# fp16 high/low pair of the transposed normalised input: split before transposing, and transpose by DMA instead of from PSUM

A Trainium2 kernel in raw Bass, reviewed for correctness before it was run.

## The reference

~~~python
import numpy as np
import jax
import jax.numpy as jnp
def _softmax(x, axis=-1):
    return jax.nn.softmax(x, axis=axis)
def _gelu(x):
    return jax.nn.gelu(x, approximate=True)
def _silu(x):
    return jax.nn.silu(x)
def _sigmoid(x):
    return jax.nn.sigmoid(x)
def _layernorm(x, axis=-1, eps=1e-05):
    m = jnp.mean(x, axis=axis, keepdims=True)
    v = jnp.var(x, axis=axis, keepdims=True)
    return (x - m) / jnp.sqrt(v + eps)
def _scatter_add(tgt, idx, src, axis=0):
    return tgt.at[idx].add(src)
def _segment_sum(src, seg, n):
    return jax.ops.segment_sum(src, seg, n)
kernel_name = 'mk_recurrent_d1_jaxref_r4_da2846'
def setup_inputs(seed: int=0):
    np.random.seed(seed)
    _w = jnp.asarray
    def _L0_attn_setup():
        import jax, jax.numpy as jnp
        import numpy as np
        D_IN = 512
        D_OUT = 512
        NUM_HEADS = 16
        HEAD_DIM = D_OUT // NUM_HEADS
        BLOCK_SIZE = 512
        BATCH = 4
        key = jax.random.key(seed)
        k_x, k_q, k_k, k_v, k_o = jax.random.split(key, 5)
        scale = 1.0 / np.sqrt(D_IN)
        return {'x': jax.random.normal(k_x, (BATCH, BLOCK_SIZE, D_IN), dtype=jnp.float32), 'Wq': jax.random.normal(k_q, (D_OUT, D_IN), dtype=jnp.float32) * scale, 'Wk': jax.random.normal(k_k, (D_OUT, D_IN), dtype=jnp.float32) * scale, 'Wv': jax.random.normal(k_v, (D_OUT, D_IN), dtype=jnp.float32) * scale, 'Wo': jax.random.normal(k_o, (D_OUT, D_OUT), dtype=jnp.float32) * scale}
    _L0_attn_in = _L0_attn_setup()
    def _L0_ffn_setup():
        import jax, jax.numpy as jnp
        import numpy as np
        B, S, D, H = (4, 512, 512, 2048)
        def fwht(x):
            orig_shape = x.shape
            n = orig_shape[-1]
            x = x.reshape(-1, n)
            h = 1
            while h < n:
                xb = x.reshape(-1, n // (2 * h), 2, h)
                a = xb[:, :, 0, :]
                b = xb[:, :, 1, :]
                x = jnp.stack([a + b, a - b], axis=2).reshape(-1, n)
                h *= 2
            scale = jnp.asarray(1.0 / np.sqrt(n), dtype=x.dtype)
            return (x * scale).reshape(orig_shape)
        key = jax.random.key(seed)
        kx, k1, k2, k3 = jax.random.split(key, 4)
        x = jax.random.normal(kx, (B, S, D), dtype=jnp.float32)
        W1 = jax.random.normal(k1, (H, D), dtype=jnp.float32) * (1.0 / np.sqrt(D))
        W2 = jax.random.normal(k2, (D, H), dtype=jnp.float32) * (1.0 / np.sqrt(H))
        W3 = jax.random.normal(k3, (H, D), dtype=jnp.float32) * (1.0 / np.sqrt(D))
        return {'x': x, 'W1': W1, 'W2': W2, 'W3': W3}
    _L0_ffn_in = _L0_ffn_setup()
    _d = {'L0_attn_x': _L0_attn_in['x'], 'L0_attn_Wq': _L0_attn_in['Wq'], 'L0_attn_Wk': _L0_attn_in['Wk'], 'L0_attn_Wv': _L0_attn_in['Wv'], 'L0_attn_Wo': _L0_attn_in['Wo'], 'L0_ffn_W1': _L0_ffn_in['W1'], 'L0_ffn_W2': _L0_ffn_in['W2'], 'L0_ffn_W3': _L0_ffn_in['W3']}
    _x0 = _d['L0_attn_x']
    _d['L0_attn_x'] = jax.random.normal(jax.random.fold_in(jax.random.key(seed), 1), (2, 1024, 512), dtype=_x0.dtype)
    del _x0
    return _d
def reference(L0_attn_x, L0_attn_Wq, L0_attn_Wk, L0_attn_Wv, L0_attn_Wo, L0_ffn_W1, L0_ffn_W2, L0_ffn_W3):
    def _L0_attn_ref(x, Wq, Wk, Wv, Wo):
        import jax, jax.numpy as jnp
        import numpy as np
        D_IN = 512
        D_OUT = 512
        NUM_HEADS = 16
        HEAD_DIM = D_OUT // NUM_HEADS
        BLOCK_SIZE = 512
        BATCH = 4
        b, t, _ = x.shape
        def proj(W):
            return (x @ W.T).reshape(b, t, NUM_HEADS, HEAD_DIM).transpose(0, 2, 1, 3)
        q, k, v = (proj(Wq), proj(Wk), proj(Wv))
        scores = jnp.einsum('bhqd,bhkd->bhqk', q, k) / jnp.sqrt(jnp.float32(HEAD_DIM))
        causal = jnp.triu(jnp.ones((t, t), dtype=bool), k=1)
        scores = jnp.where(causal, -jnp.inf, scores)
        attn = jax.nn.softmax(scores, axis=-1)
        ctx = jnp.einsum('bhqk,bhkd->bhqd', attn, v)
        ctx = ctx.transpose(0, 2, 1, 3).reshape(b, t, D_OUT)
        return ctx @ Wo.T
    def _L0_ffn_ref(x, W1, W2, W3):
        import jax, jax.numpy as jnp
        import numpy as np
        B, S, D, H = (4, 512, 512, 2048)
        def fwht(x):
            orig_shape = x.shape
            n = orig_shape[-1]
            x = x.reshape(-1, n)
            h = 1
            while h < n:
                xb = x.reshape(-1, n // (2 * h), 2, h)
                a = xb[:, :, 0, :]
                b = xb[:, :, 1, :]
                x = jnp.stack([a + b, a - b], axis=2).reshape(-1, n)
                h *= 2
            scale = jnp.asarray(1.0 / np.sqrt(n), dtype=x.dtype)
            return (x * scale).reshape(orig_shape)
        up_gate = jnp.einsum('bsd,hd->bsh', x, W1)
        up_lin = jnp.einsum('bsd,hd->bsh', x, W3)
        hidden = jax.nn.silu(up_gate) * up_lin
        hidden = fwht(hidden)
        out = jnp.einsum('bsh,dh->bsd', hidden, W2)
        return out
    x = L0_attn_x
    xn = _layernorm(x, axis=-1)
    s = _L0_attn_ref(xn, L0_attn_Wq, L0_attn_Wk, L0_attn_Wv, L0_attn_Wo)
    g = _silu(_L0_ffn_ref(xn, L0_ffn_W1, L0_ffn_W2, L0_ffn_W3))
    x = x + s * g
    return x
_drawn_inputs = setup_inputs
def setup_inputs(seed=0):
    import zlib
    import numpy as np
    out = dict(_drawn_inputs(seed))
    spreads = {}
    factors = {}
    for name, (base, spread) in spreads.items():
        noise = np.random.default_rng([zlib.crc32(name.encode()), seed]).standard_normal(out[name].shape)
        drawn = base * np.exp(spread * noise) if base else spread * noise
        out[name] = jnp.asarray(drawn.astype(out[name].dtype))
    for name, factor in factors.items():
        out[name] = (out[name] * factor).astype(out[name].dtype)
    return out
~~~

## The kernel before

This version passed the check below.

Parts that the change does not touch are left out, as marked.

~~~python
import concourse.bass as bass
from concourse import mybir
from contextlib import ExitStack
import itertools
F32 = mybir.dt.float32
F32R = mybir.dt.float32r
F16 = mybir.dt.float16
BF16 = mybir.dt.bfloat16
ALU = mybir.AluOpType
ACT = mybir.ActivationFunctionType
AX = mybir.AxisListType
P = 128
B, S, D = 2, 1024, 512
HID = 2048
NH, DH = 16, 32
KT = D // P
JT = HID // P
NT = S // P
W = 512
NC = S // W
TPC = W // P
SCALE = float(DH) ** -0.5
EPS = 1e-5
ONES_AFTER = [3, 4, 5]
X_TOP = 2048.0
W2_SCALE = 0.5 * float(HID) ** -0.5
MASKED = -1e38
VC = 66
VN = 2 * DH + 1
STACK = 3 * DH
STACK_LOADS = 3 * 16
QK_STORES = 2 * 16
STEPS = [(c, k) for c in range(NC) for k in range(TPC * (c + 1))]
NS = len(STEPS)
MAX_ORDER = [7, 0, 5, 1, 6, 2, 4, 3]
NE = 4
SLOTS = NH * NS
DRAIN = 6
CT_AT = 0
FFN_PRE = 8
MAX_AT = [-3, -2, -1, 0, 1, 3, 4, 5]
FIRST_MAX_AT = [None, None, 0, 1, 2, 3, 4, 5]
MT_AT = 7
MASK_ON_DVE = (6, 7)
V_TOP = 1024.0
WV_TOP = 32.0
V_BACK = 1.0 / (X_TOP * WV_TOP)
LOWEST = -3e38
CTX_AT = [7, 10, 15]
COPY_AT = [8, 4]
SQUARES_AT = 11
SCALE_AT, HIGH_AT = [1, 2], [2, 3]
WO_AT = [1, 2, 7, 9]
WV_ABS_AFTER = {5: (0, 1), 6: (2, 3)}
BOUND_AFTER = 9
WV_AT = {10: (0, 1), 11: (2, 3)}
MAX_BEFORE = {1: [0], 2: [1, 2], 3: [3, 4], 4: [5, 6], 5: [7]}
MT_BEFORE = 7
NB = 4
GROUPS = 4
LAST_SLAB_AT = 4
GMM = 3 * KT
FFN_SHARE = [4, 5, 4, 3, 5, 3, 4, 4, 4, 3, 5, 4]
X_PARTS = [(0, 1), (1, 2), (2, 3), (3, 4), (4, 6), (6, 8)]
XT_AFTER = {4: (4,), 5: (5,), 6: (6, 7)}
X16_AFTER = {2: (0,), 3: (1,), 4: (2, 3), 7: (6, 7), 8: (4,), 9: (5,)}
X16_ORDER = [t for g in sorted(X16_AFTER) for t in X16_AFTER[g]]
SCAN_AFTER = {10: (1,), 13: (2, 3)}
SQUARES_AFTER = {8: (0,), 13: (1,)}
SQUARES_OF_V = {4: (2,), 5: (3,)}
SCAN_FIRST, SCAN_GROUP = 4, 2
SPLIT_WK_AFTER, ROOT_AFTER = 1, 2
BUSY_FIRST, BUSY_LAST = 42, 6
STATS_AT = [(0, 1), (1, 1)]
NORM_AT = [(1, 0), (2, 0)]
FFN_ALL = NH * GROUPS * GMM
# ... lines 77 to 84 left out
def build(nc, x, wq, wk, wv, wo, w1w3, w2, hadamard, out):
    qk_parts = nc.dram_tensor("qk_parts", [4, D, S], F32R, kind="Internal").ap()
    w2b_dram = nc.dram_tensor("w2_butterflied", [JT, P, D], F32, kind="Internal").ap()
    g_dram = nc.dram_tensor("w2_transformed", [2, P, JT, D], F32R, kind="Internal").ap()
    ctx = ExitStack()
    with ctx:
        def sb(name, shape, dt, stack=ctx):
            return stack.enter_context(nc.sbuf_tensor(name, shape, dt))
        def bank(name, banks=1):
            return ctx.enter_context(nc.psum_tensor(name, [P, banks, W], F32))
        def sem(name):
            return ctx.enter_context(nc.semaphore(name))
# ... lines 97 to 127 left out
        with ExitStack() as r:
# ... lines 129 to 134 left out
            sb("room_after_p", [P, 4 * KT * S - 2 * sum(widths)], F16, r)
            w13_hi0 = sb("w13_hi0", [P, 2, D], F16, r)
            w13_lo0 = sb("w13_lo0", [P, 2, D], F16, r)
            mx = [sb(f"mx{i}", [P, NT], F32, r) for i in range(2)]
            m_hi = sb("m_hi", [NT, P], F32R, r)
# ... lines 140 to 143 left out
            sb("room_before_x", [P, 2 * D - 2 * NT - 3 * P - W - 2 * JT], F32, r)
            x16_hi = sb("x16_hi", [P, KT, S], F16, r)
            x16_lo = sb("x16_lo", [P, KT, S], F16, r)
            vparts = sb("vparts", [P, NT, NH, VC], F16, r)
            with ExitStack() as q:
                qk_hi = [sb(f"qk_hi{i}", [P, W], F32R, q) for i in range(NB)]
                qk_lo = [*(sb(f"qk_lo{i}", [P, W], F32R, q) for i in range(NB - 1)), qk_lo3]
                had = sb("had", [P, P], F32, q)
            w13_hi = [w13_hi0, sb("w13_hi1", [P, 2, D], F16, r)]
            w13_lo = [w13_lo0, sb("w13_lo1", [P, 2, D], F16, r)]
            expd = [*stage, sb("expd3", [P, W], F32, r)]
            scan = sb("scan", [P, 2, D], F32, r)
            sb("room_before_o", [P, 5 * P], F32, r)
            o_sb = [sb(f"o_sb{i}", [P, TPC, VN], F32, r) for i in range(NC)]
            rden = [sb(f"rden{i}", [P, TPC], F32, r) for i in range(NC)]
            qk_st.insert(0, sb("qk_st0", [P, 2, S], F32R, r))
        q_st = [t[:, 0, :] for t in qk_st]
        k_st = [t[:, 1, :] for t in qk_st]
        g_hi, g_lo = [sb("g_hi0", [P, JT // 2, D], F32R)], [sb("g_lo0", [P, JT // 2, D], F32R)]
        ct_hi = [sb(f"ct_hi{i}", [P, KT, P], F32R) for i in range(2)]
        ct_lo = [sb(f"ct_lo{i}", [P, KT, P], F32R) for i in range(2)]
        g_hi.append(sb("g_hi1", [P, JT // 2, D], F32R))
        g_lo.append(sb("g_lo1", [P, JT // 2, D], F32R))
        h_hi = [sb(f"h_hi{i}", [P, JT // 2, P], F32R) for i in range(2)]
        h_lo = [sb(f"h_lo{i}", [P, JT // 2, P], F32R) for i in (1, 0)][::-1]
        x_in = [sb(f"x_in{i}", [P, D], F32) for i in range(2)]
        y = [sb(f"y{i}", [P, D], F32) for i in range(2)]
        F = [bank("f0"), bank("f1")]
        SB = [bank("s0"), bank("s1")]
        M = bank("m", 2)
        X = bank("xs")
        O = bank("o")
# ... lines 176 to 182 left out
        stats_done, mv_done, var_done, sqrt_done, newton = (
            sem(n) for n in ("stats_done", "mv_done", "var_done", "sqrt_done", "newton"))
        xn_done, xt_ps, xt_hi_done, xt_lo_done = (
            sem(n) for n in ("xn_done", "xt_ps", "xt_hi_done", "xt_lo_done"))
        proj_ps, proj_hi_done, proj_lo_done = (sem(n) for n in ("proj_ps", "proj_hi_done", "proj_lo_done"))
        wv_in, wv_abs, bound_ps, v_scale_step, unscale_ps, unscale_done = (
# ... lines 189 to 191 left out
        qk_stored = [sem(f"qk_stored{i}") for i in range(NB)]
        wht_loaded = [sem(f"wht_loaded{i}") for i in range(2)]
        wht_step, wht_stored = sem("wht_step"), sem("wht_stored")
        ones_ready, ssq_ready = sem("ones_ready"), sem("ssq_ready")
        stack_in = [sem(f"stack_in{i}") for i in range(3)]
        max_ps, max_done, mt_ps, m_hi_done, m_lo_done, m_in = (
            sem(n) for n in ("max_ps", "max_done", "mt_ps", "m_hi_done", "m_lo_done", "m_in"))
        scores_ps, exp_done, mask_done, p_hi_done, p_lo_done, pv_done = (
            sem(n) for n in ("scores_ps", "exp_done", "mask_done", "p_hi_done", "p_lo_done", "pv_done"))
        max_begun, mask_begun = sem("max_begun"), sem("mask_begun")
        o_copied, rden_done, sum_done, ctx_done = (
            sem(n) for n in ("o_copied", "rden_done", "sum_done", "ctx_done"))
        x16_hi_done, x16_lo_done = sem("x16_hi_done"), sem("x16_lo_done")
        w13_scaled, w13_sum, w13_sum_ps, w13_scale_step, scan_in = sem("w13_scaled"), sem("w13_sum"), sem("w13_sum_ps"), sem("w13_scale_step"), [sem(f"scan_in{i}") for i in range(3)]
        w13_in, w13_hi_done, w13_lo_done = sem("w13_in"), sem("w13_hi_done"), sem("w13_lo_done")
        ffn_ps, tanh_done, gate_done, hidden_done = (
            sem(n) for n in ("ffn_ps", "tanh_done", "gate_done", "hidden_done"))
        ct_ps, ct_hi_done, ct_lo_done, attn_ps, attn_done = (
            sem(n) for n in ("ct_ps", "ct_hi_done", "ct_lo_done", "attn_ps", "attn_done"))
        w2_hi, w2_lo = ([v[:].rearrange("p k c -> p (k c)")[:, i * D:(i + 1) * D] for i in range(2)]
                        for v in (h_hi[1], h_lo[1]))
        had_ready, w2_hi_done, w2_lo_done = sem("had_ready"), sem("w2_hi_done"), sem("w2_lo_done")
        had_ps, g_hi_done, g_lo_done, g_stored = (
            sem(n) for n in ("had_ps", "g_hi_done", "g_lo_done", "g_stored"))
        g_in = [sem(f"g_in{i}") for i in range(2)]
# ... lines 217 to 222 left out
        y_done = [sem(f"y_done{i}") for i in range(2)]
        y_stored = [sem(f"y_stored{i}") for i in range(2)]
        block = ctx.enter_context(nc.Block())
        NQ = 2 * KT
# ... lines 227 to 237 left out
        ENGINES = 5
# ... lines 239 to 241 left out
        QK_GROUPS = ([(c, m, o) for c in range(NC - 1) for m in range(2) for o in range(KT)]
                     + [(NC - 1, m, o) for o in range(KT) for m in range(2)])
        NQK = len(QK_GROUPS)
        NG = NQK + NT
        FIRST_HEAD_GROUP = NQK - 2 * KT + 1
        FIRST_STACK = FIRST_HEAD_GROUP + 2
        def group_bank(g):
            return (F[0], O if g < NQK else SB[0], X if g < NQK else O, F[1])[g % 4][:, 0, :]
        def xt_bank(t):
            return (SB[0][:, 0, :], SB[1][:, 0, :], M[:, 0, :], M[:, 1, :])[t % 4]
        def w13_sum_bank(n):
            return X[:, 0, W - len(scan_groups[n]):W]
        scan_groups = [range(1), range(1, SCAN_FIRST)] + [range(t, t + SCAN_GROUP) for t in range(SCAN_FIRST, NH, SCAN_GROUP)]
        SUM_PLAN = {-1: 1, **{scan_groups[n][-1] - SCAN_FIRST + 1: n for n in range(2, len(scan_groups))}}
        def scan_tile(t):
            if t < SCAN_FIRST:
                return (w13[:], stages[:, 0:2, :], wv_raw[:, 0:2, :], wv_raw[:, 2:4, :])[t]
            return scan[:]
        def tiles_of(n):
            return slice(scan_groups[n][0], scan_groups[n][-1] + 1)
        def scale_steps(t):
            return 5 * next(n + 1 for n, tiles in enumerate(scan_groups) if t in tiles)
        def x16_no(b, t):
            return b * NT + X16_ORDER.index(t) + 1
        def score_cols(c, k):
            need, end = max(c * W, k * P), (c + 1) * W
            return min(need, end - 2 * P), need, end
        def max_parts(t):
            half = (t + 1) * P // 2
            if t >= TPC:
                return M[:].rearrange("p b w -> p (b w)")[:, W - half:W + half], [(0, half), (half, 2 * half)]
            return X[:, 0, 0:(t + 1) * P], [(0, (t + 1) * P)]
        def masked_by_matmul(n, t):
            return 0 < n < NH and t not in MASK_ON_DVE
        def ct_bank(t):
            return (X[:, 0, :], M[:, 1, :])[t] if t < 2 else SB[t % 2][:, 0, :]
        def had_bank(a):
            return (X, O)[a % 2][:, 0, :]
        def diagonal(s):
            c, k = STEPS[s]
            return k - c * TPC if k >= c * TPC else None
        def stacks_loaded(n):
            b, j = divmod(n, NH)
            return (b * len(range(j % 3, NH, 3)) + j // 3 + 1) * STACK_LOADS
        def load_stack(sp, n):
            for part, of in enumerate((slice(0, 3, 2), slice(0, 4, 3), slice(1, 3))):
                sp.dma_start(qk_st[n % NH % 3][part * DH:(part + 1) * DH].bitcast(F32),
                             qk_parts[of, n % NH * DH:(n % NH + 1) * DH, :].rearrange("w d s -> d w s").bitcast(F32)
# ... lines 290 to 296 left out
        MAX_PLAN = {}
# ... lines 298 to 301 left out
        CTX_PLAN = {}
# ... lines 303 to 305 left out
        MT_PLAN = {NS * (j - 1) + MT_AT: j for j in range(1, NH)}
        WO_PLAN = {SLOTS - NS + at: kt for kt, at in enumerate(WO_AT)}
        GROUP_PLAN = {}
# ... lines 309 to 313 left out
        def _(sp):
# ... lines 315 to 320 left out
            def load_first(b):
                xv = x[b].rearrange("(t p) d -> p t d", p=P)
                def load_part(i):
                    at = slice(*X_PARTS[i])
                    sp.dma_start(xb[:, at, :], xv[:, at, :]).then_inc(x_loaded[i], 16)
                for i in range(TPC):
                    load_part(i)
# ... lines 328 to 343 left out
            SLABS = {9: (store_slab, 0), 12: (load_slab, 2), 15: (store_slab, 1)}
            def project(b):
# ... lines 346 to 352 left out
                for g, (c, m, o) in enumerate(QK_GROUPS):
                    sp.wait_ge(proj_lo_done, b * NG + g + 1)
                    for part, src in enumerate((qk_hi, qk_lo)):
                        sp.dma_start(qk_parts[2 * m + part, o * P:(o + 1) * P, c * W:(c + 1) * W].bitcast(F32),
                                     src[g % NB][:].bitcast(F32)).then_inc(qk_stored[g % NB], 16)
                    if b == 0 and g in SLABS:
                        step, slab = SLABS[g]
                        step(slab)
                    if b == 0:
                        for t in SCAN_AFTER.get(g, ()):
                            scan_w13(t)
                    if g == KT:
                        load_w13(b * NH)
                    if g == FIRST_STACK:
                        for i in range(NB):
                            sp.wait_ge(qk_stored[i], (b * (NQK // NB) + (FIRST_HEAD_GROUP - i) // NB + 1) * QK_STORES)
                        if b > 0:
                            for i in range(2):
                                sp.wait_ge(y_stored[i], 1 + b * (NT // 2) * 16)
                        load_stack(sp, b * NH)
                        load_stack(sp, b * NH + 1)
                for i in range(NB):
                    sp.wait_ge(qk_stored[i], (b + 1) * (NQK // NB) * QK_STORES)
                load_w13(b * NH + 1)
                store_maxima(b * NH)
            def scan_w13(t):
                if t > SCAN_FIRST:
                    sp.wait_ge(w13_sum, t)
                elif t == 1:
                    sp.wait_ge(split_lo, NQ)
                elif t == 2:
                    sp.wait_ge(wv_lo_done, KT)
                sp.dma_start(scan_tile(t), w1w3[t]).then_inc(scan_in[t % 3], 16)
            def load_w13(n):
                after(sp, w13_lo_done, 4 * n)
                after(sp, wo_lo_done, n // NH * KT)
                if n % NH == 0:
                    sp.wait_ge(split_lo, split_no(n // NH, 5))
# ... lines 391 to 428 left out
            def tail(b):
# ... lines 430 to 449 left out
                def store_y(tp, i):
                    sp.wait_ge(y_done[i], tp + (b * NT // 2 + 1))
                    sp.dma_start(out[b, bass.ds((tp * 2 + i) * P, P), :], y[i][:]).then_inc(y_stored[i], 16)
                sp.wait_ge(ctx_done, (b + 1) * NH * NC)
                load_x(0, 0)
# ... lines 455 to 467 left out
                if b + 1 == B:
                    for i in range(2):
                        sp.wait_ge(y_stored[i], 1 + (b + 1) * (NT // 2) * 16)
            load_first(0)
            load_slab(0)
# ... lines 473 to 479 left out
        def _(pool):
# ... lines 481 to 491 left out
            def slab_step(s, st, half, part):
# ... lines 493 to 513 left out
                else:
                    at = slice(part * h * P // 2, (part + 1) * h * P // 2)
                    o, a, c = dv[:, :, half, at], sv[:, :, 0, at], sv[:, :, 1, at]
                pool.tensor_tensor(o, a, c, ALU.subtract if half else ALU.add).then_inc(wht_step, 1)
            def transform_slab(s, stages=4):
                for st in range(stages):
# ... lines 520 to 571 left out
            for b in range(B):
# ... lines 573 to 575 left out
                if b == 0:
                    pool.memset(ones_r[:].bitcast(F32), 1.0).then_inc(ones_ready, 1)
                    pool.memset(w13_ssq[:], 0.0).then_inc(ssq_ready, 1)
                    pool.wait_ge(xn_done, NT)
                    transform_slab(0)
                    transform_slab(1)
# ... lines 582 to 588 left out
        def _(act):
            def split_weight(b, i):
                act.wait_ge(weight_in[i % 5], weights_loaded(b, i))
                act.activation(w_hi[i // KT][:, i % KT, :], raw[i % 5], ACT.Copy).then_inc(split_hi, 1)
            def split_wv(b, kt):
                act.wait_ge(wv_scaled, b * KT + kt + 1)
                act.activation(wv_hi[:, kt, :], wv_raw[:, kt, :], ACT.Copy, scale=WV_TOP).then_inc(wv_hi_done, 1)
            def root(b, half):
                c = slice(half * TPC, (half + 1) * TPC)
                act.wait_ge(var_done, 2 * b + half + 1)
                act.activation(std[:, c], var[:, c], ACT.Sqrt).then_inc(sqrt_done, 1)
            def xt(b, t):
                act.wait_ge(xt_ps, b * NT + t + 1)
                if b > 0 and t == 0:
                    act.wait_ge(h_used[0], 1 + b * NT)
                act.activation(xt_hi[:, :, t * P:(t + 1) * P], xt_bank(t).rearrange("p (k c) -> p k c", k=KT),
                               ACT.Copy).then_inc(xt_hi_done, 1)
            def x16(b, t):
                act.wait_ge(xt_lo_done, b * NT + t + 1)
                act.activation(x16_hi[:, :, t * P:(t + 1) * P], xt_bank(t).rearrange("p (k c) -> p k c", k=KT),
                               ACT.Copy, scale=X_TOP).then_inc(x16_hi_done, 1)
            def project(b):
                def qk(g):
                    act.wait_ge(proj_ps, b * NG + g + 1)
                    if b > 0 or g >= NB:
                        act.wait_ge(qk_stored[g % NB], (b * NQK + g) // NB * QK_STORES)
                    act.activation(qk_hi[g % NB][:], group_bank(g), ACT.Copy,
                                   scale=SCALE if QK_GROUPS[g][1] == 0 else 1.0).then_inc(proj_hi_done, 1)
                if b == 0:
                    root(b, 0)
                    for i in range(KT - 1):
                        split_weight(b, i)
                    for t in range(TPC):
                        xt(b, t)
                    split_weight(b, KT - 1)
                for g in range(NQK):
# ... lines 625 to 628 left out
                    if b == 0 and g == ROOT_AFTER:
                        root(b, 1)
                    for t in XT_AFTER.get(g, ()):
                        xt(b, t)
                    if g - 1 in WV_AT:
# ... lines 634 to 640 left out
                if b == 0:
                    act.wait_ge(had_in, 16)
                    act.activation(had_r[:], had[:], ACT.Copy).then_inc(had_ready, 1)
                for t in range(NT):
                    g = NQK + t
                    act.wait_ge(proj_ps, b * NG + g + 1)
                    act.activation(vparts[:, t, :, DH:2 * DH], group_bank(g).rearrange("p (h d) -> p h d", h=NH),
                                   ACT.Copy, scale=V_BACK).then_inc(proj_hi_done, 1)
                    if t == 1:
                        for m in range(2):
# ... lines 651 to 685 left out
            def tanh(n, c):
# ... lines 687 to 691 left out
                after(act, w13_scale_step, scale_steps(n) if n < NH else 0)
                act.activation(hidden_part(n, c), F[0][:], ACT.Tanh, scale=w13_half[:, n % NH:n % NH + 1]).then_inc(tanh_done, 1)
            def w13_squares(n):
                if n == 0:
# ... lines 696 to 701 left out
            def w13_high(n, m):
                after(act, ffn_ps, (n - 1) * GROUPS)
                act.wait_ge(w13_scaled, 2 * n + m + 1)
                act.activation(w13_hi[n % 2][:, m, :], w13[:, m, :], ACT.Copy).then_inc(w13_hi_done, 1)
            def maxima_hi(n):
                act.wait_ge(mt_ps, n + 1)
                if n - 1 in SUM_PLAN:
                    act.wait_ge(w13_sum_ps, SUM_PLAN[n - 1] + 1)
                after(act, m_in, n * 32)
                act.activation(m_hi[:], X[0:NT, 0, 0:P], ACT.Copy, scale=-1.0).then_inc(m_hi_done, 1)
            def heads(b):
                n0 = b * NH
# ... lines 714 to 741 left out
            def ct_high(b, t):
# ... lines 743 to 745 left out
                act.activation(ct_hi[t % 2][:], ct_bank(t).rearrange("p (k c) -> p k c", k=KT),
                               ACT.Copy).then_inc(ct_hi_done, 1)
            def tail(b):
                def hidden_hi(t, halves=(0, 1)):
                    for i in halves:
                        act.wait_ge(h_used[i], 1 + t + b * NT)
                        act.activation(h_hi[i][:], hidden[:, i * (JT // 2):(i + 1) * (JT // 2), bass.ds(t * P, P)],
                                       ACT.Copy).then_inc(h_hi_done[i], 1)
                def w2_high(a):
                    act.wait_ge(w2_in[a % 5], (a // 5 + 1) * 16)
                    if a >= 2:
                        act.wait_ge(had_ps, a - 1)
                    act.activation(w2_hi[a % 2], raw[a % 5], ACT.Copy).then_inc(w2_hi_done, 1)
                def attn_copy(t):
                    act.wait_ge(attn_ps, b * NT + t + 1)
                    act.activation(ctx_nat[:, t, :], M[:, t % 2, :], ACT.Copy).then_inc(attn_done, 1)
                if b == 0:
                    act.wait_ge(pv_done, NH * NS)
# ... lines 764 to 781 left out
                def gate(tp, i):
                    act.wait_ge(h_used[1], 1 + tp * 2 + (i + 1 + b * NT))
                    act.wait_ge(y_stored[i], 1 + (tp + b * NT // 2) * 16)
                    act.activation(y[i][:], F[i][:, 0, :], ACT.Tanh, scale=0.5).then_inc(silu_t, 1)
                hidden_hi(0, (1,))
                for tp in range(NT // 2 - 1):
# ... lines 788 to 808 left out
        def _(dve):
            begin_at_one(dve, *silu_a)
            def split_weight(b, i):
                dve.wait_ge(split_hi, split_no(b, i) + 1)
                hi, lo = w_hi[i // KT], w_lo[i // KT]
                dve.tensor_tensor(lo[:, i % KT, :], raw[i % 5], hi[:, i % KT, :].bitcast(F32),
                                  ALU.subtract).then_inc(split_lo, 1)
            def wv_absolute(kt):
                if kt == 0:
                    dve.wait_ge(wv_in, 16)
                w = wv_raw[:, kt, :]
                dve.scalar_tensor_tensor(wv_abs_r[:, kt, :], w, -1.0, w, ALU.mult, ALU.max).then_inc(wv_abs, 1)
            def scale_of_v(step):
                bits = v_scale[:].bitcast(mybir.dt.int32)
# ... lines 823 to 834 left out
            def scale_wv(b, kt):
                dve.wait_ge(v_scale_step, 2)
                dve.wait_ge(wv_in, (b + 1) * 16)
                dve.tensor_tensor(wv_raw[:, kt, :], wv_raw[:, kt, :], v_scale[:], ALU.mult).then_inc(wv_scaled, 1)
            def split_wv(b, kt):
                dve.wait_ge(wv_hi_done, b * KT + kt + 1)
                dve.scalar_tensor_tensor(wv_lo[:, kt, :], wv_raw[:, kt, :], WV_TOP, wv_hi[:, kt, :],
                                         ALU.mult, ALU.subtract).then_inc(wv_lo_done, 1)
            def statistics(b, half):
                for t in range(half * TPC, (half + 1) * TPC):
                    for i, (first, _) in enumerate(X_PARTS):
                        if first == t:
                            dve.wait_ge(x_loaded[i], (b + 1) * 16)
                    dve.bn_stats(stats[:, t, :], xb[:, t, :]).then_inc(stats_done, 1)
            def normalise(b, half):
                tiles, c = range(half * TPC, (half + 1) * TPC), slice(half * TPC, (half + 1) * TPC)
# ... lines 851 to 854 left out
                dve.wait_ge(mv_done, (n + 1) * TPC)
                dve.tensor_scalar(var[:, c], mv[:, c, 1], EPS, None, ALU.add).then_inc(var_done, 1)
                dve.wait_ge(sqrt_done, n + 1)
                dve.reciprocal(tmp[:, c], std[:, c]).then_inc(newton, 1)
                dve.wait_ge(newton, 4 * n + 1)
                dve.scalar_tensor_tensor(tmp[:, c], tmp[:, c], 0.5, var[:, c], ALU.mult, ALU.mult).then_inc(newton, 1)
                dve.wait_ge(newton, 4 * n + 2)
                dve.scalar_tensor_tensor(tmp[:, c], std[:, c], 0.5, tmp[:, c], ALU.mult, ALU.add).then_inc(newton, 1)
                dve.wait_ge(newton, 4 * n + 3)
                dve.reciprocal(rstd[:, c], tmp[:, c]).then_inc(newton, 1)
                dve.wait_ge(newton, 4 * n + 4)
                for t in tiles:
                    dve.tensor_scalar(xb[:, t, :], xb[:, t, :], mv[:, t, 0:1], rstd[:, t:t + 1],
                                      ALU.subtract, ALU.mult).then_inc(xn_done, 1)
            def xt(b, t):
                dve.wait_ge(xt_hi_done, b * NT + t + 1)
                at = (slice(None), slice(None), slice(t * P, (t + 1) * P))
                dve.tensor_tensor(xt_lo[at], xt_bank(t).rearrange("p (k c) -> p k c", k=KT),
                                  xt_hi[at].bitcast(F32), ALU.subtract).then_inc(xt_lo_done, 1)
            def x16(b, t):
                dve.wait_ge(x16_hi_done, x16_no(b, t))
                at = (slice(None), slice(None), slice(t * P, (t + 1) * P))
                dve.scalar_tensor_tensor(x16_lo[at], xt_bank(t).rearrange("p (k c) -> p k c", k=KT), X_TOP,
                                         x16_hi[at], ALU.mult, ALU.subtract).then_inc(x16_lo_done, 1)
            def scale_of_w13(n):
                at = (slice(None), tiles_of(n))
                power, scale = (v[at].bitcast(mybir.dt.int32) for v in (w13_pow, w13_scale))
                dve.wait_ge(w13_sum_ps, n + 1)
                dve.tensor_scalar(power, w13_sum_bank(n).bitcast(mybir.dt.int32), 1, 0x7F800000,
                                  ALU.logical_shift_right, ALU.bitwise_and).then_inc(w13_scale_step, 1)
                dve.wait_ge(w13_scale_step, 5 * n + 1)
                dve.tensor_scalar(scale, power, 0x7F800000, 0, ALU.bitwise_xor, ALU.bitwise_or
                                  ).then_inc(w13_scale_step, 1)
                dve.tensor_scalar(w13_half[at], w13_pow[at], 2.0 ** 49 / X_TOP, None, ALU.mult
                                  ).then_inc(w13_scale_step, 1)
                dve.scalar_tensor_tensor(w13_unscale[at], w13_pow[at], 2.0 ** 100 / X_TOP ** 2, w13_pow[at], ALU.mult,
                                         ALU.mult).then_inc(w13_scale_step, 1)
                dve.wait_ge(w13_scale_step, 5 * n + 2)
                dve.tensor_scalar(w13_scale[at], w13_scale[at], 2.0 ** -51, 2.0 ** 76, ALU.mult, ALU.min
                                  ).then_inc(w13_scale_step, 1)
            def project(b):
                def qk(g):
                    dve.wait_ge(proj_hi_done, b * NG + g + 1)
                    ps, hi = group_bank(g), qk_hi[g % NB][:].bitcast(F32)
                    dve.scalar_tensor_tensor(qk_lo[g % NB][:], ps, SCALE if QK_GROUPS[g][1] == 0 else 1.0, hi,
                                             ALU.mult, ALU.subtract).then_inc(proj_lo_done, 1)
                if b == 0:
                    statistics(b, 0)
# ... lines 903 to 966 left out
            def maxima_lo(n):
                dve.wait_ge(m_hi_done, n + 1)
                dve.scalar_tensor_tensor(m_lo[:], X[0:NT, 0, 0:P], -1.0, m_hi[:].bitcast(F32), ALU.mult,
                                         ALU.subtract).then_inc(m_lo_done, 1)
            def probs_lo(q):
                s = q % NS
# ... lines 973 to 993 left out
            def hide(n, c):
# ... lines 995 to 997 left out
                dve.scalar_tensor_tensor(hidden_part(n, c), hidden_part(n, c), w13_unscale[:, n % NH:n % NH + 1],
                                         F[1][:], ALU.mult, ALU.mult).then_inc(hidden_done, 1)
            def heads(b):
                n0 = b * NH
# ... lines 1002 to 1024 left out
            def ct_low(b, t):
                dve.wait_ge(ct_hi_done, b * NT + t + 1)
                dve.tensor_tensor(ct_lo[t % 2][:], ct_bank(t).rearrange("p (k c) -> p k c", k=KT),
                                  ct_hi[t % 2][:].bitcast(F32), ALU.subtract).then_inc(ct_lo_done, 1)
            def tail(b):
                def hidden_lo(t, halves=(0, 1)):
                    for i in halves:
                        dve.wait_ge(h_hi_done[i], t + (b * NT + 1))
                        dve.tensor_tensor(h_lo[i][:],
                                          hidden[:, i * (JT // 2):(i + 1) * (JT // 2), bass.ds(t * P, P)],
                                          h_hi[i][:].bitcast(F32), ALU.subtract).then_inc(h_lo_done[i], 1)
                def w2_low(a):
                    dve.wait_ge(w2_hi_done, a + 1)
# ... lines 1038 to 1058 left out
                def finish(tp, i):
# ... lines 1060 to 1064 left out
                    dve.tensor_tensor(y[i][:].unsqueeze(1), y[i][:].unsqueeze(1), ctx_nat[:, bass.ds(t, 1), :],
                                      ALU.mult).then_inc(silu_s, 1)
                    dve.wait_ge(silu_s, t + (b * NT + 1))
                    dve.wait_ge(x_again[i], (tp + (b * NT // 2 + 1)) * 16)
# ... lines 1069 to 1092 left out
                tail(b)
            end_phase(dve, 1)
        @block.tensor
        def _(pe):
            begin_at_one(pe, *h_used)
            def three(o, a_hi, a_lo, b_hi, b_lo, first, last):
                pe.matmul(o, a_hi, b_hi, start=first, stop=False)
                pe.matmul(o, a_hi, b_lo, start=False, stop=False)
                return pe.matmul(o, a_lo, b_hi, start=False, stop=last)
            def transpose_xn(b, t):
                pe.wait_ge(xn_done, b * NT + t + 1)
                if t >= 4:
                    pe.wait_ge(x16_lo_done, x16_no(b, t - 4))
                for kt in range(KT):
                    mm = pe.transpose(xt_bank(t)[:, kt * P:(kt + 1) * P], xb[:, t, kt * P:(kt + 1) * P],
                                      ident[:])
                mm.then_inc(xt_ps, 1)
            def keep_busy(times):
                for _ in range(times):
                    pe.transpose(F[1][:, 0, 0:P], ident[:], ident[:])
            def project(b):
                def first_groups():
                    def products(g, p):
                        r = QK_GROUPS[g][2]
                        w, v = (w_hi, w_hi, w_lo)[p][0], (xt_hi, xt_lo, xt_hi)[p]
# ... lines 1118 to 1128 left out
                    products(0, 0)
                    pe.wait_ge(xt_lo_done, b * NT + TPC)
                    products(0, 1)
                    products(1, 0)
# ... lines 1133 to 1135 left out
                def group(g):
                    if g >= 4:
                        pe.wait_ge(proj_lo_done, b * NG + g - 3)
                    elif b > 0 and g == 3:
                        pe.wait_ge(silu_a[1], 1 + b * (NT // 2))
                    o = group_bank(g)
                    if g < NQK:
                        c, m, r = QK_GROUPS[g]
                        pe.wait_ge(xt_lo_done, b * NT + (c + 1) * TPC)
                        pe.wait_ge(split_lo, split_no(b, (m + 1) * KT))
                    else:
                        t = g - NQK
                        pe.wait_ge(wv_lo_done, (b + 1) * KT)
                        pe.wait_ge(x16_lo_done, x16_no(b, t))
                    for kt in range(KT):
                        if g < NQK:
                            a = [w[m][:, kt, r * P:(r + 1) * P] for w in (w_hi, w_lo)]
                            v = [xt[:, kt, c * W:(c + 1) * W] for xt in (xt_hi, xt_lo)]
                        else:
                            a = [xt[:, kt, t * P:(t + 1) * P] for xt in (x16_hi, x16_lo)]
                            v = [w[:, kt, :] for w in (wv_hi, wv_lo)]
                        mm = three(o, *a, *v, kt == 0, kt == KT - 1)
                    mm.then_inc(proj_ps, 1)
                if b == 0:
                    keep_busy(BUSY_FIRST)
                    for t in range(TPC):
# ... lines 1162 to 1164 left out
                for g in range(2, NG):
# ... lines 1166 to 1174 left out
                    group(g)
                    for t in XT_AFTER.get(g, ()):
                        transpose_xn(b, t)
                    if b == 0 and g == BOUND_AFTER:
                        bound_of_v()
                    if b == 0 and g == 3 * KT:
                        transpose_v_scale()
                    if b == 0 and g == NQK:
                        pe.wait_ge(proj_lo_done, NQK - 1)
                        sum_of_squares(0)
                for r in range(FIRST_MAX_AT.count(None)):
                    maxima(b * NH + 1, r)
                pe.wait_ge(proj_lo_done, (b + 1) * NG - 3)
                ffn(b * NH, 0, FFN_PRE)
            def bound_of_v():
                pe.wait_ge(ones_ready, 2)
                pe.wait_ge(xt_lo_done, NT)
                pe.wait_ge(x16_lo_done, x16_no(0, 6))
                for kt in range(KT):
                    pe.wait_ge(wv_abs, kt + 1)
                    pe.matmul(M[:, 0, :], ones_r[:], wv_abs_r[:, kt, :], start=kt == 0, stop=kt == KT - 1
                              ).then_inc(bound_ps, 1)
            def transpose_v_scale():
                pe.wait_ge(v_scale_step, 2)
                pe.wait_ge(x16_lo_done, x16_no(0, 7))
                for kt in range(KT):
                    mm = pe.transpose(M[:, 1, kt * P:(kt + 1) * P], v_scale[:, kt * P:(kt + 1) * P], ident[:])
                mm.then_inc(unscale_ps, 1)
            def sum_of_squares(n):
                pe.wait_ge(w13_sum, scan_groups[n][-1] + 1)
                pe.matmul(w13_sum_bank(n), ones_r[:].bitcast(F32), w13_ssq[:, tiles_of(n)], start=True, stop=True
                          ).then_inc(w13_sum_ps, 1)
            def maxima(n, r):
                t, q, k = MAX_ORDER[r], q_st[n % NH % 3], k_st[n % NH % 3]
                if r == 0:
                    pe.wait_ge(stack_in[n % NH % 3], stacks_loaded(n))
                if r == 1:
# ... lines 1212 to 1385 left out
def kernel(L0_attn_x, L0_attn_Wq, L0_attn_Wk, L0_attn_Wv, L0_attn_Wo, L0_ffn_W1, L0_ffn_W2, L0_ffn_W3):
# ... lines 1387 to 1406 left out
    args = [nc.dram_tensor(n, a.shape, mybir.dt.from_np(a.dtype), kind="ExternalInput").ap()
            for n, a in arrays.items()]
    out = nc.dram_tensor("out", (B, S, D), F32, kind="ExternalOutput").ap()
# ... lines 1410 to 1413 left out
~~~

## The change

The V projection and the FFN read the normalised input, transposed, as an fp16 high/low pair scaled by `X_TOP`. The change makes that pair in natural layout: ScalarE writes `xn_hi` from `xb`, and VectorE writes the remainder into `xn_lo`. The sync queue then transposes both into `x16_hi` and `x16_lo` by DMA. The PSUM banks holding the fp32 transposes are released as soon as `xt_hi` and `xt_lo` are taken, and the fp16 split no longer reads PSUM. Two staging slots live in space that `qk_st0` takes later, so no extra SBUF is used.

~~~diff
--- before.py
+++ after.py
@@ -155,8 +155,11 @@
             scan = sb("scan", [P, 2, D], F32, r)
             sb("room_before_o", [P, 5 * P], F32, r)
             o_sb = [sb(f"o_sb{i}", [P, TPC, VN], F32, r) for i in range(NC)]
             rden = [sb(f"rden{i}", [P, TPC], F32, r) for i in range(NC)]
+            with ExitStack() as q:
+                xn_hi = [sb(f"xn_hi{i}", [P, D], F16, q) for i in range(2)]
+                xn_lo = [sb(f"xn_lo{i}", [P, D], F16, q) for i in range(2)]
             qk_st.insert(0, sb("qk_st0", [P, 2, S], F32R, r))
         q_st = [t[:, 0, :] for t in qk_st]
         k_st = [t[:, 1, :] for t in qk_st]
         g_hi, g_lo = [sb("g_hi0", [P, JT // 2, D], F32R)], [sb("g_lo0", [P, JT // 2, D], F32R)]
@@ -200,9 +203,10 @@
             sem(n) for n in ("scores_ps", "exp_done", "mask_done", "p_hi_done", "p_lo_done", "pv_done"))
         max_begun, mask_begun = sem("max_begun"), sem("mask_begun")
         o_copied, rden_done, sum_done, ctx_done = (
             sem(n) for n in ("o_copied", "rden_done", "sum_done", "ctx_done"))
-        x16_hi_done, x16_lo_done = sem("x16_hi_done"), sem("x16_lo_done")
+        xn_hi_done, xn_lo_done = sem("xn_hi_done"), sem("xn_lo_done")
+        x16_in = [sem(f"x16_in{i}") for i in range(2)]
         w13_scaled, w13_sum, w13_sum_ps, w13_scale_step, scan_in = sem("w13_scaled"), sem("w13_sum"), sem("w13_sum_ps"), sem("w13_scale_step"), [sem(f"scan_in{i}") for i in range(3)]
         w13_in, w13_hi_done, w13_lo_done = sem("w13_in"), sem("w13_hi_done"), sem("w13_lo_done")
         ffn_ps, tanh_done, gate_done, hidden_done = (
             sem(n) for n in ("ffn_ps", "tanh_done", "gate_done", "hidden_done"))
@@ -262,8 +266,12 @@
         def scale_steps(t):
             return 5 * next(n + 1 for n, tiles in enumerate(scan_groups) if t in tiles)
         def x16_no(b, t):
             return b * NT + X16_ORDER.index(t) + 1
+        def x16_slot(b, t):
+            return (x16_no(b, t) - 1) % 2
+        def x16_landed(no):
+            return (no + 1) // 2 * 32
         def score_cols(c, k):
             need, end = max(c * W, k * P), (c + 1) * W
             return min(need, end - 2 * P), need, end
         def max_parts(t):
@@ -362,9 +370,13 @@
                         for t in SCAN_AFTER.get(g, ()):
                             scan_w13(t)
                     if g == KT:
                         load_w13(b * NH)
+                    for t in X16_AFTER.get(g, ()):
+                        transpose_x16(b, t)
                     if g == FIRST_STACK:
+                        for i in range(2):
+                            sp.wait_ge(x16_in[i], x16_landed((b + 1) * NT - 1 + i))
                         for i in range(NB):
                             sp.wait_ge(qk_stored[i], (b * (NQK // NB) + (FIRST_HEAD_GROUP - i) // NB + 1) * QK_STORES)
                         if b > 0:
                             for i in range(2):
@@ -374,8 +386,13 @@
                 for i in range(NB):
                     sp.wait_ge(qk_stored[i], (b + 1) * (NQK // NB) * QK_STORES)
                 load_w13(b * NH + 1)
                 store_maxima(b * NH)
+            def transpose_x16(b, t):
+                slot = x16_slot(b, t)
+                sp.wait_ge(xn_lo_done, x16_no(b, t))
+                for dst, src in ((x16_hi, xn_hi), (x16_lo, xn_lo)):
+                    sp.dma_start_transpose(dst[:, :, t * P:(t + 1) * P], src[slot][:]).then_inc(x16_in[slot], 16)
             def scan_w13(t):
                 if t > SCAN_FIRST:
                     sp.wait_ge(w13_sum, t)
                 elif t == 1:
@@ -603,11 +620,16 @@
                     act.wait_ge(h_used[0], 1 + b * NT)
                 act.activation(xt_hi[:, :, t * P:(t + 1) * P], xt_bank(t).rearrange("p (k c) -> p k c", k=KT),
                                ACT.Copy).then_inc(xt_hi_done, 1)
             def x16(b, t):
-                act.wait_ge(xt_lo_done, b * NT + t + 1)
-                act.activation(x16_hi[:, :, t * P:(t + 1) * P], xt_bank(t).rearrange("p (k c) -> p k c", k=KT),
-                               ACT.Copy, scale=X_TOP).then_inc(x16_hi_done, 1)
+                no, slot = x16_no(b, t), x16_slot(b, t)
+                act.wait_ge(xn_done, b * NT + t + 1)
+                if b > 0 and no == b * NT + 1:
+                    for i in range(2):
+                        act.wait_ge(y_stored[i], 1 + b * (NT // 2) * 16)
+                if no > 2:
+                    act.wait_ge(x16_in[slot], x16_landed(no - 2))
+                act.activation(xn_hi[slot][:], xb[:, t, :], ACT.Copy, scale=X_TOP).then_inc(xn_hi_done, 1)
             def project(b):
                 def qk(g):
                     act.wait_ge(proj_ps, b * NG + g + 1)
                     if b > 0 or g >= NB:
@@ -871,12 +893,12 @@
                 at = (slice(None), slice(None), slice(t * P, (t + 1) * P))
                 dve.tensor_tensor(xt_lo[at], xt_bank(t).rearrange("p (k c) -> p k c", k=KT),
                                   xt_hi[at].bitcast(F32), ALU.subtract).then_inc(xt_lo_done, 1)
             def x16(b, t):
-                dve.wait_ge(x16_hi_done, x16_no(b, t))
-                at = (slice(None), slice(None), slice(t * P, (t + 1) * P))
-                dve.scalar_tensor_tensor(x16_lo[at], xt_bank(t).rearrange("p (k c) -> p k c", k=KT), X_TOP,
-                                         x16_hi[at], ALU.mult, ALU.subtract).then_inc(x16_lo_done, 1)
+                slot = x16_slot(b, t)
+                dve.wait_ge(xn_hi_done, x16_no(b, t))
+                dve.scalar_tensor_tensor(xn_lo[slot][:], xb[:, t, :], X_TOP, xn_hi[slot][:], ALU.mult, ALU.subtract
+                                         ).then_inc(xn_lo_done, 1)
             def scale_of_w13(n):
                 at = (slice(None), tiles_of(n))
                 power, scale = (v[at].bitcast(mybir.dt.int32) for v in (w13_pow, w13_scale))
                 dve.wait_ge(w13_sum_ps, n + 1)
@@ -1101,9 +1123,9 @@
                 return pe.matmul(o, a_lo, b_hi, start=False, stop=last)
             def transpose_xn(b, t):
                 pe.wait_ge(xn_done, b * NT + t + 1)
                 if t >= 4:
-                    pe.wait_ge(x16_lo_done, x16_no(b, t - 4))
+                    pe.wait_ge(xt_lo_done, b * NT + t - 3)
                 for kt in range(KT):
                     mm = pe.transpose(xt_bank(t)[:, kt * P:(kt + 1) * P], xb[:, t, kt * P:(kt + 1) * P],
                                       ident[:])
                 mm.then_inc(xt_ps, 1)
@@ -1145,9 +1167,9 @@
                         pe.wait_ge(split_lo, split_no(b, (m + 1) * KT))
                     else:
                         t = g - NQK
                         pe.wait_ge(wv_lo_done, (b + 1) * KT)
-                        pe.wait_ge(x16_lo_done, x16_no(b, t))
+                        pe.wait_ge(x16_in[x16_slot(b, t)], x16_landed(x16_no(b, t)))
                     for kt in range(KT):
                         if g < NQK:
                             a = [w[m][:, kt, r * P:(r + 1) * P] for w in (w_hi, w_lo)]
                             v = [xt[:, kt, c * W:(c + 1) * W] for xt in (xt_hi, xt_lo)]
@@ -1188,16 +1210,15 @@
                 ffn(b * NH, 0, FFN_PRE)
             def bound_of_v():
                 pe.wait_ge(ones_ready, 2)
                 pe.wait_ge(xt_lo_done, NT)
-                pe.wait_ge(x16_lo_done, x16_no(0, 6))
                 for kt in range(KT):
                     pe.wait_ge(wv_abs, kt + 1)
                     pe.matmul(M[:, 0, :], ones_r[:], wv_abs_r[:, kt, :], start=kt == 0, stop=kt == KT - 1
                               ).then_inc(bound_ps, 1)
             def transpose_v_scale():
                 pe.wait_ge(v_scale_step, 2)
-                pe.wait_ge(x16_lo_done, x16_no(0, 7))
+                pe.wait_ge(xt_lo_done, NT)
                 for kt in range(KT):
                     mm = pe.transpose(M[:, 1, kt * P:(kt + 1) * P], v_scale[:, kt * P:(kt + 1) * P], ident[:])
                 mm.then_inc(unscale_ps, 1)
             def sum_of_squares(n):
~~~

## The check

The check is the build for the chip, then a run in the instruction-level simulator with its race detector on. The run must end, and the outputs must be finite and agree with the reference within bounds. The ways it can end:

A. it passes
B. a data race: two accesses to the same memory (SBUF, PSUM or DRAM) that nothing orders, a PSUM bank conflict among them
C. a semaphore race: a wait that different increments can meet, or an increment or clear that is not ordered with a wait and can change what the wait sees
D. deadlock or hang: instructions wait on each other for ever, whether the build finds the cycle, the simulator stops, or the run times out
E. NaN or inf turns up in an output or on the way
F. wrong values: finite, but they differ from the reference by more than the check allows
G. a read of memory that was never written or still holds another tile's data, or an access out of bounds
H. the build refuses the kernel: no space, an operand or instruction that the hardware rules do not allow, or a check of the builder such as low-precision accumulation
I. the chip stops the program with an error

## The review, before the run

**Transposing DMA (least trusted).** `sp.dma_start_transpose(dst[:, :, t * P:(t + 1) * P], src[slot][:])` turns a [128, 512] source into a [128, 4, 128] destination.
- The result must satisfy `x16[p, k, c] = xn[c, k*128 + p]`, the order the PE transposes give. The text shown does not prove that the builder accepts the 3-D destination or splits the 512 columns this way.
- The rest fits the Trainium skill's page "DMA: Bandwidth & Descriptors": 2-byte dtype, partitions a multiple of 16, destination in SBUF, issued from SP.
- Destination steps are 256 and 2048 bytes. From the visible sizes, `xn_hi0` starts a multiple of 32 bytes into region `r`.
- All transposes shown use the one SP stream, so that page's two-stream corruption does not arise.

**Staging slots.** The order of tiles is 0,1,2,3,6,7,4,5, with numbers 1..8 alternating slots.
- Each pair adds 32 to `x16_in[slot]`. `x16_landed` gives 32,32,64,64,96,96,128,128, then 160 for number 9 in slot 0. These match.
- ScalarE waits `x16_landed(no - 2)` before overwriting `xn_hi[slot]`. VectorE overwrites `xn_lo[slot]` only after `xn_hi_done`, so it inherits that wait.
- Pair no+2 cannot be issued before pair no has landed. Increments of different pairs therefore cannot meet one wait.
- Both sources are complete at issue: `xn_lo_done` follows `xn_hi_done`.

**Aliases of the staging.** In `r`, `vparts` ends at about 72.5 KiB, and `had` ends near 87 KiB. `xn_*` takes about 87.06–91.06 KiB, past `had`.
- `qk_st0` starts at the same place. SP waits for both slots at 128 (256 in the second batch) before `load_stack`.
- In the tail layout, `xn_*` overlaps the end of `h_lo[0]` and part of `x_in`. The first `x16` of batch 1 waits `y_stored[i]` at 65 for both i. Every y store follows its matmuls and its read of `x_in`, so both are free.

**x16 destination in batch 1.** It lies over `g_hi[1]`. The same `y_stored` wait reaches SP through `xn_hi_done` and `xn_lo_done`, so the batch 0 readers have finished.

**Longer life of `xb`.** ScalarE and VectorE now read `xb` up to g=9. If `qk_st[1]` or `qk_st[2]` shares its space, the FIRST_STACK wait (g=11) precedes both stack loads. Some allocations are not shown. If `wv_raw` were laid over `xb`, tiles 0–3 would race, but nothing visible suggests it.

**PSUM banks.** `transpose_xn` for t≥4 waits `xt_lo_done` at `b * NT + t - 3`, which is tile t-4 finished. That subtraction is now the last reader of the bank. `bound_of_v` (M0) and `transpose_v_scale` (M1) wait `xt_lo_done` at NT, covering tiles 6 and 7. V groups in SB0 and maxima in M come after PE has already waited for all eight tiles in the c=1 QK groups.

**PE readers of x16.** Each V group waits for its own tile, with 128 on both slots by tile 5. `ffn(b * NH, 0, FFN_PRE)` follows all V groups, so every column has landed.

**Deadlock.** ScalarE at g=4 needs pairs 1 and 2, which SP issues after g=2 and g=3. Those need `qk(2)`, `qk(3)` and the first two `x16` calls, which ScalarE has already run. At g=7 it needs pairs 3 and 4, issued at g=4 after `load_w13`, whose `split_lo` target belongs to weights split before group 4. At g=9 SP waits on the Pool slab first; this delays tile 5, but nothing visible in that transform depends on tile 5. The last y stores are issued in the tail, before batch 1's loop.

**Numerics.** Values near 5 scale to about 10240, inside fp16. The split uses the same expression as before, on the same fp32 values. VectorE's two SBUF inputs both start at partition 0.

**Names.** Hidden lines could still mention `x16_lo_done`, which would fail at build. The visible uses are all replaced.

Chances: A 0.66, B 0.08, C 0.02, D 0.04, E 0.01, F 0.07, G 0.02, H 0.09, I 0.01.

Forecast: A.

## The result

The version passed the check. It also gave the right result on a Trainium2 chip.

## Which parts matter

Each of these was run through the same check:

- the change without its part at lines 366 to 378 (from `if g == FIRST_STACK:`) of the kernel before: deadlocked ("DeadlockException: Deadlock detected! / simulate(): machine quiescent with 18 timeline(s) still parked — deadlock: /   core 0 I-2485: parked on SemWait { wait: SyncWait { sync_type: semaphore, id: 178, ant_name: Some("x16_in0"), wait_mode: sem_ge_imm, wait_value: Some(32), wait_reg: None }, receive_overhead_ns: 8 }")

## Why

The change moves the fp16 split ahead of the transpose. ScalarE and VectorE fill one of two staging slots, and SP transposes both halves by DMA into `x16_hi` and `x16_lo`. The version passed, so its orderings held under the race detector. The reasons below come from the code.

**Who raises `x16_in`.** Only `transpose_x16` does, and its only visible call is in SP's loop: `for t in X16_AFTER.get(g, ()):`. The run with that part left out deadlocked with a timeline parked on `x16_in0` at 32.

In code order, ScalarE's third `x16` call comes first: it needs `x16_landed(1)`, which is 32 on slot 0. PE's first V group waits for the same value later, at g = 16. No holder existed, since nothing was left to raise the semaphore. The message names no engine; by reading, ScalarE is stopped first. That run also removed the two waits at `FIRST_STACK`, so it does not test them separately.

**Slot counts.** The tiles take numbers 1 to 8 in the order 0, 1, 2, 3, 6, 7, 4, 5, in alternating slots. Each number adds 16 for the high half and 16 for the low half. `(no + 1) // 2 * 32` gives 32 for numbers 1 and 2, and 128 for 7 and 8.

ScalarE waits `x16_landed(no - 2)` before rewriting `xn_hi[slot]`. VectorE rewrites `xn_lo[slot]` only after `xn_hi_done`. Number no+2 therefore cannot be in flight with no, and a full count means both halves have landed. A target of 16 per pair could be met before both halves land (not run).

**No cycle.** ScalarE reuses a slot at g = 4 for pairs issued at g = 2 and 3, at g = 7 for pairs issued at g = 4, and at g = 8 and 9 for those issued at g = 7. SP issues each pair after waiting on an earlier `proj_lo_done`, so the supplier precedes the waiter. This takes ScalarE's and VectorE's hidden call sites to follow the same `X16_AFTER` plan, and the other waits in SP's loop, such as the one on `split_lo` in `load_w13`, to need nothing from a later group.

**Memory shared over time.** By the visible sizes the staging starts past the end of `had` and shares its start with `qk_st0`. The last transpose is issued at g = 9. At g = 11 SP waits for 128 on both slots (256 in the second batch) before `load_stack`.

Taking the hidden allocations to fill the room left for them, in batch 1 the staging lies over the end of `h_lo[0]` and part of `x_in`, and `x16_hi` and `x16_lo` over `g_hi[1]`. ScalarE's wait on both `y_stored` semaphores at 65 comes before its first write, and SP inherits it through `xn_lo_done`. Whether other waits would still order batch 0's tail before batch 1's writes without it is not shown, and that was not run.

**PSUM banks.** The fp16 split no longer reads PSUM, so VectorE's `xt` subtraction is the last reader. `b * NT + t - 3` is the count once tile t-4 is done; one less would free the bank a tile early (not run). `bound_of_v` and `transpose_v_scale` wait for `xt_lo_done` at `NT`, which covers tiles 6 and 7.

**Values.** Old and new split the same scaled number; only the place of the transpose changed. The correct output shows that the DMA transpose gave the layout `p k c` that the V projection expects.

**Not settled.** Where `xb` and `wv_raw` lie is not shown, so the longer life of `xb` rests on the passing run. No run shows that each new wait is needed on its own.

## On a chip

The Trainium skill's page "DMA: Bandwidth & Descriptors" says two transposing streams in flight together can silently corrupt both destinations on the chip, and nothing shown says whether the simulator models this. Here every DMA transpose shown is issued from SP, and the run on a Trainium2 chip gave the right result. How often that chip run was repeated is not shown.

## The review in hindsight

The forecast was right. What decided it was counting `x16_landed` as "32,32,64,64,96,96,128,128" and seeing that ScalarE's wait on `no - 2` keeps two pairs of one slot from being in flight on one semaphore. Beside that stood the alias check, which placed the staging past the end of `had`, at the start of `qk_st0`, and in the tail over `h_lo[0]` and `x_in`. It named a wait that closes the overlap with `qk_st0` and one that closes the overlaps in the tail.

The deadlock section placed the reuses at g = 4 and g = 7 after the SP trips that supply them; it did not spell out those at g = 8 and g = 9, which wait for pairs issued at g = 7. The run with SP's calls left out fits this: without them the first target of 32 on `x16_in0` is never reached.

The place named as least trusted was the layout that `dma_start_transpose` gives for a 3-D destination. The text could not prove it, and the review said so while still forecasting a pass. The run settled it.

The remark about `wv_raw` over `xb` was left open in the same way. The code that would close it is not shown, so no step of the review is at fault.

## What to carry to other kernels

When a compute copy is replaced by a DMA through a small ring of staging slots, check three things: that the new semaphore has an issuer in every trip, that the slot's last transfers are waited for before the slot is refilled, and that the issuer needs nothing that the waiting engine does only after that wait. With the issuing calls removed, this kernel deadlocked at the first target of 32. The skill's DMA page says only the full count means all the data has landed, so where two transfers share a semaphore, wait for their sum and keep the next pair from starting before it. The same page asks that all crossbar transposes in flight belong to one stream.
